# A change to a kernel

A Trainium2 kernel in raw Bass. Each change is traced through the code before it is run; then its result is given, and at the end why.

## The inputs

From the reference program:

~~~python
kernel_name = 'mk_vit_tower_d2_tok_img1024_r4_e45bf7'
~~~

The reference program's inputs, by name, type and shape:

~~~text
x: float32 [32, 3, 96, 96]
L0_tok_W_lin: float32 [256, 768]
L0_tok_b_lin: float32 [256]
L0_tok_class_token: float32 [1, 1, 256]
L0_tok_position_embeddings: float32 [1, 37, 256]
L0_attn_wq: float32 [16, 64, 256]
L0_attn_wk: float32 [16, 64, 256]
L0_attn_wv: float32 [16, 64, 256]
L0_attn_wo: float32 [256, 1024]
L0_ffn_w1: float32 [256, 1024]
L0_ffn_b1: float32 [1024]
L0_ffn_w2: float32 [1024, 256]
L0_ffn_b2: float32 [256]
L1_attn_Wq: float32 [256, 1024]
L1_attn_Wk: float32 [256, 1024]
L1_attn_Wv: float32 [256, 1024]
L1_attn_Wo: float32 [1024, 256]
L1_attn_bo: float32 [256]
L1_ffn_gate_weight: float32 [8, 256]
L1_ffn_w1: float32 [8, 1024, 256]
L1_ffn_b1: float32 [8, 1024]
L1_ffn_w2: float32 [8, 256, 1024]
L1_ffn_b2: float32 [8, 256]
~~~

## The kernel

This version passes the check below. Parts that the changes do not touch are left out, as marked.

~~~python
from contextlib import ExitStack
import concourse.bass as bass
from concourse import mybir
F32 = mybir.dt.float32
F32R = mybir.dt.float32r
BF16 = mybir.dt.bfloat16
I32 = mybir.dt.int32
ALU = mybir.AluOpType
ACT = mybir.ActivationFunctionType
AX_X = mybir.AxisListType.X
P = 128
B, C, IMG, PATCH = 32, 3, 96, 16
SIDE = IMG // PATCH
TOK = SIDE * SIDE + 1
D = 256
KD = D // P
KF = C * PATCH * PATCH // P
HEADS, DH = 16, 64
HD = HEADS * DH
KO = HD // P
FF = 1024
KH = FF // P
E = 8
TOPK = 4 * 256 * 6
NLOG = B * TOK * E
GI = 3
GW = GI * TOK + 1
MASK_ROWS = TOK + GI
NG = -(-B // GI)
NTOK = [min(GI, B - g * GI) * TOK for g in range(NG)]
T = (NG - 1) * GW + NTOK[-1]
GC = 3
CW = GC * GW
NC = -(-NG // GC)
CHUNKS = [(c * CW, min(CW, T - c * CW)) for c in range(NC)]
MW = 2 * -(-T // (2 * NC))
MCHUNKS = [(c * MW, min(MW, T - c * MW)) for c in range(NC)]
TM = GI * TOK
GROUPS = [list(range(c * GC, min((c + 1) * GC, NG))) for c in range(NC)]
QH = 4
UNITS = [(c, half, g) for c in range(NC) for half in range(2) for g in GROUPS[c]]
NUNIT = len(UNITS)
LAST = [max(u for u in range(NUNIT) if UNITS[u][0] == c) for c in range(NC)]
LN_ORDER = [(0, 0)] + [(i + n, j) for i in (0, 2) for c in range(NC) for n, j in ((0, c + 1), (1, c - 1))
                       if 0 <= j < NC] + [(1, NC - 1), (2, 0), (3, NC - 1)]
LN_ORDER.sort(key=lambda nc: (nc[0] // 2, 2 * (nc[1] - 1) + 4 * (nc[0] % 2) + nc[0] % 2))
EPS = 1e-5
UNIT = 256.0
MAGIC = 1.5 * 2.0 ** 23
KNOT = 64.0
MAGIC_F = MAGIC / KNOT
MAGIC_Y = MAGIC / UNIT
MAGIC_F_BITS = 0x48400000
KNOT_BITS = int(KNOT) - 1
BL = 32
BIG = 3.4028234663852886e38
S_POS = 0
S_CLS = S_POS + KD * TOK
S_BLIN = S_CLS + KD
S_BO = S_BLIN + KD
# ... lines 61 to 64 left out
S_GATE = S_B2M + KD * E
S_END = S_GATE + KD * E
SPLITS = 4
NP = KH * NC // 2
PIECE = KD * 1024
WSLOTS = 4
def vit_tower(nc, x, w_lin, weights, small, ident_in, mask_in, b1_in, out):
    with ExitStack() as ctx:
        def sb(name, shape, dt=F32):
            return ctx.enter_context(nc.sbuf_tensor(name, shape, dt))
        def sem(name):
            return ctx.enter_context(nc.semaphore(name))
# ... lines 77 to 101 left out
        mean_w = sb("mean_w", [P, P])
# ... lines 103 to 119 left out
        bank = {n: ctx.enter_context(nc.psum_tensor(n, [P, 512], F32))
                for n in ("D0", "D1", "S0", "S1", "T0", "T1", "O0", "O1")}
        BD = [bank["D0"], bank["D1"]]
        BS = [bank["S0"], bank["S1"]]
        BT = [bank["T0"], bank["T1"]]
        BO = [bank["O0"], bank["O1"]]
        BH = BD + BS
        BJ = BD + [BO[1]]
        BLN = BT[1]
# ... lines 129 to 140 left out
        dve_line = sem("dve_line")
# ... lines 142 to 146 left out
        h_set = sem("h_set")
# ... lines 148 to 204 left out
        FIRST_W = 1 + NC
        NSTART = FIRST_W + 2
        LATE_W = FIRST_W + 4
        NPIECE = FIRST_W + len(weights)
        W2_FF = FIRST_W + 5
        def past(i):
            return 1 if i > W2_FF else 0
        def ring(i):
            return i if i < 2 else i - 3 - past(i)
        def piece_split(i):
            if i >= LATE_W:
                return (dve_split, i - LATE_W + 1 - past(i))
            return (start_split, i + 1) if i < NSTART else (pool_split, i - NSTART + 1)
        def slot(j):
            return (j if j < 6 else j + 3) % WSLOTS
        def piece_place(i):
            if i == 0:
                return [wslot[:, WSLOTS - 1, k, 0:KF * D] for k in range(2)]
            if i < FIRST_W:
                c = i - 1
                return [hid[:, c % 2, k, 0:KF * CHUNKS[c][1]] for k in range(2)]
            return [wslot[:, slot(i - FIRST_W), k, :] for k in range(2)]
        def piece_raw(i):
            if 2 <= i <= 3:
                n = KF * CW
                return work[:, :, :].rearrange("p m n -> p (m n)")[:, (i - 2) * n:(i - 2) * n + piece_size(i)]
            if i == 4:
                return vbuf[:, :, :].rearrange("p s n -> p (s n)")[:, 0:piece_size(i)]
            return raw[:, ring(i) % 2, 0:piece_size(i)]
        def landed(eng, i):
            if 2 <= i <= 4:
                eng.wait_ge(patch_in[i - 2], 16)
            else:
                k = ring(i)
                eng.wait_ge(raw_in[k % 2], 16 * (k // 2 + 1))
        def x0_half(t, k):
            n = KF * CHUNKS[0][1] // 2
            return t[:, k * n:(k + 1) * n]
        def piece_size(i):
            return KF * D if i == 0 else KF * CHUNKS[i - 1][1] if i < FIRST_W else PIECE
        def place_free(i):
            if i < FIRST_W:
                return (emb_mm, KD * (i - 2)) if i >= 3 else None
            j = i - FIRST_W
            if j < WSLOTS - 1:
                return None
            return [(emb_mm, KD * NC),
                    (qk_mm[0], 16 * NC - 4), None, (qk_mm[0], 16 * NC), (v_mm[0], NUNIT), (out_mm[0], KD * NC),
                    (ff1_mm, KH * NC), (qk_mm[1], 16 * NC - 4), (qk_mm[1], 16 * NC), (v_mm[1], NUNIT),
                    (out_mm[1], KD * NC),
                    ][j - 3] if j < 14 else ((m1_mm, m2_mm)[j % 2], (KH, KD)[j % 2] * NC * ((j - 14) // 2 + 1))
        W_QKVO = [0, 6]
        W_FF, W_MOE = 4, 10
        def weight(j, k, width):
            return wslot[:, slot(j), k, :].rearrange("p (a n) -> p a n", n=width)
        def wait_weight(eng, j):
            eng.wait_ge(*piece_split(FIRST_W + j))
        def v_half(u):
            return vbuf[:, u // 2 % 2, u % 2 * 512:(u % 2 + 1) * 512]
        def cols(g):
            return slice(g * GW, g * GW + NTOK[g])
        def ff_bufs(p):
            w = CHUNKS[2 * p // KH][1]
            def pair(t, k):
                return t[:, 2 * k * CW:2 * (k + 1) * CW].rearrange("p (i n) -> p i n", i=2)
# ... lines 270 to 278 left out
        def ff_rows(p):
            c, m = 2 * p // KH, 2 * p % KH
            return work[:, KH * (c % 2) + m:KH * (c % 2) + m + 2, 0:CHUNKS[c][1]]
        def moe_add(pool, e, c, dc):
            a, w = MCHUNKS[c]
            j = (e * NC + c) * KD + dc
            pool.wait_ge(m_y, j + 1)
            if j >= KD * NC:
                pool.wait_ge(h_moe, j - KD * NC + 1)
            nc.gpsimd.tensor_tensor(h[:, dc, a:a + w], h[:, dc, a:a + w], moe_y(j)[:, 0:w],
                                    ALU.add).then_inc(h_moe, 1)
        def moe_first(pool, j):
            c, dc = j // KD, j % KD
            a, w = MCHUNKS[c]
            pool.wait_ge(gb_act, PLACE[0, c] + 1)
            pool.wait_ge(m_y, j + 1)
            y = moe_y0(j)[:, 0:w]
            nc.gpsimd.tensor_tensor(y, y, moe_gate(0, c)[:, 0:w], ALU.mult).then_inc(y0_gated, 1)
            pool.wait_ge(y0_gated, j + 1)
            nc.gpsimd.tensor_tensor(h[:, dc, a:a + w], h[:, dc, a:a + w], y, ALU.add).then_inc(h_moe, 1)
        GT_BATCH = [range(k, min(k + 4, NG)) for k in range(0, NG, 4)]
        SPREAD = [(e, c) for e in [1, 0] + list(range(2, E)) for c in range(NC)]
        PLACE = {ec: i for i, ec in enumerate(SPREAD)}
        def spread_at(e, c, m):
            if e == 1 and c == 2:
                return m
            return PLACE[e, m // 2] if e >= 2 and c == 1 and m % 2 else None
        def moe_y0(j):
            return vbuf[:, j // 3, j % 3 * CW:(j % 3 + 1) * CW] if j < 6 else probs[:, j - 6, 0:CW]
        def moe_hid(s, k):
            j, m, w = s // KH, s % KH, MCHUNKS[s // KH % NC][1]
            return hid[:, j % 2, k, m * CW:m * CW + w]
        def moe_g(s):
            return work[:, s % 4, :]
        def moe_y(j):
            return work[:, 4 + j % 4, :]
        def moe_gate(e, c):
            return work[:, 8 + (e % 2) * NC + c, :]
        def heads_out(k, c, half, a, nt):
            m = QH * half
            return hid[:, c % 2, k, :].rearrange("p (m n) -> p m n", n=CW)[:, m:m + QH, a:a + nt]
        def out_pair(nt):
            return BO[0][:, 0:QH * GW].rearrange("p (m n) -> p m n", n=GW)[:, :, 0:nt]
        def before(n, c):
            i = LN_ORDER.index((n, c))
            return LN_ORDER[i - 1] if i else None
        def tail_weight(l):
            return (FIRST_W + W_FF, FIRST_W + 6) if l == 0 else (FIRST_W + W_MOE, FIRST_W + W_MOE + 1)
        def place_in_half(u):
            c, half, g = UNITS[u]
            return GROUPS[c].index(g), len(GROUPS[c])
        def qk_blocks(u):
            if u >= NUNIT:
                return []
            c, half, g = UNITS[u]
            if half == 1 and c + 1 == NC:
                return []
            p, n = place_in_half(u)
            first = 16 * c + 8 * (half + 1)
            return list(range(first + 8 * p // n, first + 8 * (p + 1) // n))
        def out_due(u):
            return LAST.index(u - 2) if u - 2 in LAST else None
        def ln_due(l, u):
            if not 0 <= u < NUNIT:
                return None
            c, half, g = UNITS[u]
            n, chunk = 2 * l + half, c - 1 if half else c + 1
            return (n, chunk) if place_in_half(u)[0] == 0 and 0 <= chunk < NC else None
        def job_names():
            names = [("qk", i) for i in range(8)]
            for u in range(NUNIT + 2):
                if u < NUNIT:
                    names.append(("v", u))
                blocks = [("qk", i) for i in qk_blocks(u)]
                if out_due(u) is not None:
                    blocks = [("out", KD * out_due(u) + dc) for dc in range(KD)] + blocks
                names += blocks
            return {name: i for i, name in enumerate(names)}, names
        JOB, JOBS = job_names()
        def job_bank(kind, i):
            return BJ[JOB[kind, i] % 3]
        def job_bank_free(l, kind, i):
            j = JOB[kind, i] - 3
            if j < 0:
                if l == 0:
                    return (h_set, KD * (NC - 1) + j + 4) if j + 3 < KD else None
                return (ff_t, KH * NC + j) if j + 3 < KD else (ff2_ev, KD * NC)
            old, k = JOBS[j]
            return ({"qk": qk_act, "v": v_dve, "out": h_attn}[old][l], k + 1)
        def qk_row(i):
            half, k = i // 8 % 2, i % 8
            return KO * (k // QH) + QH * half + k % QH
# ... lines 371 to 407 left out
        def _(pool):
            nc.gpsimd.memset(mean_w[:, :], 1.0 / D).then_inc(consts, 1)
            nc.gpsimd.memset(c_eps[:, :], EPS).then_inc(consts, 1)
            nc.gpsimd.memset(one_r[:, :].bitcast(F32), 1.0).then_inc(consts, 1)
            nc.gpsimd.memset(b1r[:, :].bitcast(F32), 0.0).then_inc(consts, 1)
# ... lines 413 to 415 left out
            def split(i):
                pool.wait_ge(high_ready, i + 1 - past(i))
                high, low = piece_place(i)
                nc.gpsimd.tensor_tensor(low, piece_raw(i), high.bitcast(F32), ALU.subtract).then_inc(pool_split, 1)
            def normalise(l):
                for q in range(2 * NUNIT):
                    nt, k = NTOK[UNITS[q // 2][2]], QH * (q % 4)
                    pr = probs[0:nt, q % 4, :].rearrange("p (h n) -> p h n", h=QH)[:, :, 0:nt]
                    rb = rsum[0:nt, k:k + QH].rearrange("p (h n) -> p h n", n=1).to_broadcast([nt, QH, nt])
                    pool.wait_ge(s_inv[l], q + 1)
                    nc.gpsimd.tensor_tensor(pr, pr, rb, ALU.mult).then_inc(p_norm[l], 1)
            for i in range(NSTART, FIRST_W + W_FF):
                split(i)
            normalise(0)
            normalise(1)
            for e in range(1, E):
                for c in range(NC):
# ... lines 433 to 435 left out
                    for dc in range(KD):
                        moe_add(pool, e, c, dc)
        def split_products(pe, psum, w, xs, n, last_sem, between=None, first=True):
            k = 0
            for i in range(n):
                (wh, wl), (xh, xl) = w(i), xs(i)
                for a, b in ((wh, xh), (wh, xl), (wl, xh)):
                    mm = pe.matmul(psum, a, b, start=(first and k == 0), stop=(k == 3 * n - 1))
                    k += 1
                if between is not None and i == n // 2 - 1:
                    between()
            mm.then_inc(last_sem, 1)
        @block.tensor
        def _(pe):
            def hidden(slot, kk, a, w):
                return [hid[:, slot, k, kk * CW + a:kk * CW + a + w] for k in range(2)]
            def normed(kk, sl):
                return [xn[:, k, kk, sl] for k in range(2)]
            def embed(c, dc):
                a, w = CHUNKS[c]
                if dc == 0:
                    pe.wait_ge(*((x0_low, 1) if c == 0 else piece_split(1 + c)))
                if c >= 1:
                    pe.wait_ge(h_set, KD * (c - 1) + dc + 1)
                wl = [wslot[:, WSLOTS - 1, k, 0:KF * D].rearrange("p (a n) -> p a n", n=D) for k in range(2)]
                split_products(pe, BD[dc][:, 0:w],
                               lambda i: [t[:, i, dc * P:(dc + 1) * P] for t in wl],
                               lambda i: [hid[:, c % 2, k, i * w:(i + 1) * w] for k in range(2)],
                               KF, emb_mm,
                               between=(lambda: pe.wait_ge(*piece_split(1))) if c == 0 and dc == 0 else None)
            NORMED = [h_set, h_attn[0], h_ff, h_attn[1]]
            def mean(n, c):
                a, w = CHUNKS[c]
                pe.wait_ge(NORMED[n], KD * (c + 1))
                if before(n, c):
                    n0, c0 = before(n, c)
                    pe.wait_ge(ln_out[n0], c0 + 1)
                for k in range(KD):
                    mm = pe.matmul(BLN[:, 0:w], mean_w[:, :], h[:, k, a:a + w],
                                   start=(k == 0), stop=(k == KD - 1))
                mm.then_inc(ln_mean[n], 1)
            def variance(n, c):
                a, w = CHUNKS[c]
                pe.wait_ge(ln_sq[n], c + 1)
                for k in range(KD):
                    mm = pe.matmul(BLN[:, 0:w], mean_w[:, :], sq[:, k, 0:w],
                                   start=(k == 0), stop=(k == KD - 1))
                mm.then_inc(ln_var[n], 1)
            def attention(l, n):
                q_w, k_w, v_w, o_w = (W_QKVO[l] + i for i in range(4))
                def take_bank(kind, i):
                    if job_bank_free(l, kind, i):
                        pe.wait_ge(*job_bank_free(l, kind, i))
                def project_qk(i):
                    c, row = i // 16, qk_row(i)
                    a, w = CHUNKS[c]
                    wj = (q_w, k_w)[row // KO]
                    mc = row % KO
                    if i % 16 == 0:
                        pe.wait_ge(ln_out[n], c + 1)
                    if i < 8 and i % QH == 0:
                        wait_weight(pe, wj)
                    take_bank("qk", i)
                    split_products(pe, job_bank("qk", i)[:, 0:w],
                                   lambda k: [weight(wj, p, HD)[:, k, mc * P:(mc + 1) * P] for p in range(2)],
                                   lambda k: normed(k, slice(a, a + w)), KD, qk_mm[l])
                def project_v(u):
                    c, half, g = UNITS[u]
                    if u == 0:
                        wait_weight(pe, v_w)
                    take_bank("v", u)
                    split_products(pe, job_bank("v", u)[0:NTOK[g], :],
                                   lambda i: normed(i, cols(g)),
                                   lambda i: [weight(v_w, k, HD)[:, i, half * 512:(half + 1) * 512]
                                              for k in range(2)], KD, v_mm[l])
                def scores(u):
                    c, half, g = UNITS[u]
                    nt, a = NTOK[g], g * GW - CHUNKS[c][0]
                    if u == 0:
                        pe.wait_ge(masks, 2)
# ... lines 516 to 533 left out
                def transposes(q):
                    nt = NTOK[UNITS[q // 2][2]]
                    pe.wait_ge(p_norm[l], q + 1)
                    if q >= 1:
                        pe.wait_ge(t_dve[l], q)
                    for i in range(QH):
                        mm = pe.transpose(BT[0][0:nt, i * GW:i * GW + nt],
                                          probs[0:nt, q % 4, i * GW:i * GW + nt], ident[0:nt, 0:nt])
                    mm.then_inc(t_mm[l], 1)
                def values(u):
# ... lines 544 to 549 left out
                    for i in range(QH):
                        for r in range(2):
                            k = 2 * i + r
                            mm = pe.matmul(BO[0][r * DH:(r + 1) * DH, i * GW:i * GW + nt],
                                           v_half(u)[0:nt, k * DH:(k + 1) * DH],
                                           probsT[0:nt, r, i * GW:i * GW + nt], start=True, stop=True,
                                           skip_group_check=True)
                    mm.then_inc(o_mm[l], 1)
                def project_out(c, dc):
                    a, w = CHUNKS[c]
                    if c == 0 and dc == 0:
                        wait_weight(pe, o_w)
                    pe.wait_ge(o_low[l], LAST[c] + 1)
                    take_bank("out", KD * c + dc)
                    split_products(pe, job_bank("out", KD * c + dc)[:, 0:w],
                                   lambda i: [weight(o_w, k, D)[:, i, dc * P:(dc + 1) * P] for k in range(2)],
                                   lambda i: hidden(c % 2, i, 0, w), KO, out_mm[l])
                for i in range(8):
                    project_qk(i)
                for u in range(NUNIT + 2):
                    blocks, due = qk_blocks(u), out_due(u)
                    if u < NUNIT:
                        scores(u)
                    if 0 <= u - 1 < NUNIT:
                        transposes(2 * u - 2)
                    if u < NUNIT:
                        project_v(u)
                    if ln_due(l, u):
                        mean(*ln_due(l, u))
                    if 0 <= u - 1 < NUNIT:
                        transposes(2 * u - 1)
                    if due is not None:
                        project_out(due, 0)
                    else:
                        for i in blocks[:1]:
                            project_qk(i)
                    if 0 <= u - 1 < NUNIT:
                        values(u - 1)
                    if due is not None:
                        project_out(due, 1)
                    for i in blocks[0 if due is not None else 1:]:
                        project_qk(i)
                    if ln_due(l, u - 1):
                        variance(*ln_due(l, u - 1))
            pe.wait_ge(*piece_split(0))
            embed(0, 0)
            embed(0, 1)
            embed(1, 0)
            pe.wait_ge(consts, 1)
            mean(0, 0)
            embed(1, 1)
            variance(0, 0)
            for c in (2, 3):
                for dc in range(KD):
                    embed(c, dc)
            attention(0, 0)
            def ff_up(c):
                a, w = CHUNKS[c]
                pe.wait_ge(ln_out[1], c + 1)
                if c == 0:
                    wait_weight(pe, W_FF)
                for m in range(KH):
                    s = KH * c + m
                    if s >= 4:
                        pe.wait_ge(ff_t, s - 3)
                    elif s == 0:
                        pe.wait_ge(h_attn[0], KD * NC)
                        pe.wait_ge(b1_ready, 3)
                    pe.matmul(BH[s % 4][:, 0:w], b1r[:, m * P:(m + 1) * P], one_r[:, 0:1].to_broadcast([P, w]), start=True, stop=False)
                    split_products(pe, BH[s % 4][:, 0:w],
                                   lambda i: [weight(W_FF, k, FF)[:, i, m * P:(m + 1) * P] for k in range(2)],
                                   lambda i: normed(i, slice(a, a + w)), KD, ff1_mm, first=False)
                    if c == 0 and m == 1:
                        mean(1, 3)
                    if c == 0 and m == 3:
                        variance(1, 3)
                    if c >= 2 and m == 1:
                        ff_down(c - 2)
                    if c == 2 and m == KH - 1:
# ... lines 629 to 649 left out
            def router():
                pe.wait_ge(params, 5)
                for g in range(NG):
                    pe.wait_ge(ln_out[3], g // GC + 1)
                    split_products(pe, BO[0][0:NTOK[g], g * E:(g + 1) * E],
                                   lambda i: normed(i, cols(g)),
                                   lambda i: [gateR[:, k, i * E:(i + 1) * E] for k in range(2)], KD,
                                   log_mm)
            def sum_counts(i):
                pe.wait_ge(cnt_ready, i + 1)
                pe.matmul(BT[1][:, 0:1], mean_w[:, :], count[:, i % 2:i % 2 + 1], start=True,
                          stop=True).then_inc(cnt_mm, 1)
            def moe_up(e, c):
                a, w = MCHUNKS[c]
# ... lines 664 to 687 left out
            def turn_gates(b):
                if b >= 2:
                    pe.wait_ge(gt_ready, b - 1)
                for k, g in enumerate(GT_BATCH[b]):
                    for row in (0, DH):
                        mm = pe.matmul(BT[b % 2][row:row + E, k * GW:k * GW + TM],
                                       gates[0:TM, g * E:(g + 1) * E], ident[0:TM, 0:TM],
                                       start=True, stop=True, skip_group_check=True)
                mm.then_inc(gt_mm, 1)
            def spread_gate(i):
                e, c = SPREAD[i]
                a, w = MCHUNKS[c]
                if i == 0:
                    pe.wait_ge(gt_ready, len(GT_BATCH))
                    pe.wait_ge(gt_pick, 2)
                if i >= 2:
                    pe.wait_ge(gb_act, i - 1)
                pe.matmul(BT[i % 2][:, 0:w], pick[:, e:e + 1].to_broadcast([P, P]), gateT[:, a:a + w],
                          start=True, stop=True).then_inc(gb_mm, 1)
            def moe_down(e, c):
                a, w = MCHUNKS[c]
# ... lines 709 to 738 left out
        def _(act):
            def high_part(i):
                landed(act, i)
                if place_free(i):
                    act.wait_ge(*place_free(i))
                nc.scalar.activation(piece_place(i)[0], piece_raw(i), ACT.Copy).then_inc(high_ready, 1)
# ... lines 745 to 753 left out
            act.wait_ge(small_in, 16)
            def square(n, c):
                w = CHUNKS[c][1]
                act.wait_ge(ln_xc[n], c + 1)
                if before(n, c):
                    n0, c0 = before(n, c)
                    act.wait_ge(ln_var[n0], c0 + 1)
                nc.scalar.activation(sq[:, :, 0:w], xc[:, :, 0:w], ACT.Square).then_inc(ln_sq[n], 1)
            def inv_root(n, c):
                w = CHUNKS[c][1]
                act.wait_ge(ln_var[n], c + 1)
                if before(n, c):
                    n0, c0 = before(n, c)
                    act.wait_ge(ln_out[n0], c0 + 1)
                nc.scalar.activation(rt[:, 0:w], BLN[:, 0:w], ACT.Ln,
                                     bias=c_eps[:, 0:1]).then_inc(ln_ln[n], 1)
                act.wait_ge(ln_ln[n], c + 1)
                nc.scalar.activation(rs[:, 0:w], rt[:, 0:w], ACT.Exp, scale=-0.5).then_inc(ln_rs[n], 1)
            def attention(l):
                def move_q(i):
                    w, row = CHUNKS[i // 16][1], qk_row(i)
                    act.wait_ge(qk_mm[l], i + 1)
                    nc.scalar.activation(work[:, row, 0:w], job_bank("qk", i)[:, 0:w], ACT.Copy,
                                         scale=DH ** -0.5 if row < KO else 1.0).then_inc(qk_act[l], 1)
                def exps(q):
                    nt = NTOK[UNITS[q // 2][2]]
                    act.wait_ge(s_max[l], q + 1)
                    if q >= 4:
                        act.wait_ge(t_mm[l], q - 3)
                    for i in range(QH):
                        k = QH * (q % 4) + i
                        nc.scalar.activation(probs[0:nt, q % 4, i * GW:i * GW + nt],
                                             BS[q % 2][0:nt, i * GW:i * GW + nt], ACT.Exp,
                                             bias=negmax[0:nt, k:k + 1],
                                             accum_out=sums[0:nt, k:k + 1]).then_inc(s_exp[l], 1)
                def high_out(u):
                    c, half, g = UNITS[u]
                    nt, a = NTOK[g], g * GW - CHUNKS[c][0]
                    act.wait_ge(o_mm[l], u + 1)
                    if c >= 2:
                        act.wait_ge(out_mm[l], KD * (c - 1))
                    nc.scalar.activation(heads_out(0, c, half, a, nt), out_pair(nt),
                                         ACT.Copy).then_inc(o_high[l], 1)
                for i in range(8):
                    move_q(i)
                high_part(FIRST_W + W_QKVO[l] + 3)
                for u in range(NUNIT + 1):
                    blocks, due = qk_blocks(u), out_due(u)
                    if ln_due(l, u - 2):
                        inv_root(*ln_due(l, u - 2))
                    if u < NUNIT:
                        exps(2 * u)
                        exps(2 * u + 1)
                    n = 0 if due is not None else 1
                    for i in blocks[:n]:
                        move_q(i)
                    if u >= 1:
                        high_out(u - 1)
                    for i in blocks[n:]:
                        move_q(i)
                    if ln_due(l, u):
                        square(*ln_due(l, u))
                    if u in (NUNIT - 3, NUNIT - 2):
                        high_part(tail_weight(l)[u - (NUNIT - 3)])
            square(0, 0)
            high_part(4)
            inv_root(0, 0)
            high_part(FIRST_W)
            high_part(FIRST_W + 1)
            high_part(FIRST_W + 2)
            attention(0)
            def ff_load(s):
                v = ff_bufs(s // 2)[0][:, s % 2, :]
                act.wait_ge(ff1_mm, s + 1)
                if s // 2 >= 3:
                    act.wait_ge(ff_q, s // 2 - 2)
                nc.scalar.activation(v, BH[s % 4][:, 0:CHUNKS[s // KH][1]], ACT.Identity,
                                     bias=c_magic[:, 0:1], scale=UNIT).then_inc(ff_t, 1)
            def ff_knots(p):
                v, y1, y0 = ff_bufs(p)
                act.wait_ge(ff_knot, p + 1)
                if p >= 3:
                    act.wait_ge(ff_hid, 2 * (p - 2))
                nc.scalar.activation(y0, y1, ACT.Gelu, bias=c_knot0[:, 0:1], scale=1.0 / UNIT).then_inc(ff_y0, 1)
                act.wait_ge(ff_y0, p + 1)
                nc.scalar.activation(y1, y1, ACT.Gelu, bias=c_knot1[:, 0:1], scale=1.0 / UNIT).then_inc(ff_y1, 1)
            for p in range(-1, NP):
# ... lines 841 to 845 left out
                if p == -1:
                    square(1, 3)
                    inv_root(1, 3)
                if p in (KH, 3 * KH // 2):
# ... lines 850 to 856 left out
            def spread(i):
                e, c = SPREAD[i]
                w = MCHUNKS[c][1]
                act.wait_ge(gb_mm, i + 1)
                if e >= 2:
                    act.wait_ge(m_y, KD * ((e - 2) * NC + c + 1))
                nc.scalar.activation(moe_gate(e, c)[:, 0:w], BT[i % 2][:, 0:w], ACT.Copy).then_inc(gb_act, 1)
            for s in range(E * NC * KH):
                e, c, m = s // (NC * KH), s // KH % NC, s % KH
# ... lines 866 to 886 left out
        def _(dve):
            done = [0]
            def tick(ins):
                done[0] += 1
                ins.then_inc(dve_line, 1)
                return done[0]
            def link(ins):
                dve.wait_ge(dve_line, tick(ins))
            def low_part(i):
                dve.wait_ge(high_ready, i + 1)
                high, low = piece_place(i)
                nc.vector.tensor_tensor(low, piece_raw(i), high.bitcast(F32), ALU.subtract).then_inc(start_split, 1)
            def low_quarter(i, k):
                dve.wait_ge(high_ready, i + 1 - past(i))
                high, low = piece_place(i)
                sl = slice(k * PIECE // SPLITS, (k + 1) * PIECE // SPLITS)
                nc.vector.tensor_tensor(low[:, sl], piece_raw(i)[:, sl], high.bitcast(F32)[:, sl],
                                        ALU.subtract).then_inc(dve_split if k == SPLITS - 1 else dve_part, 1)
            def set_h(c):
                for dc in range(KD):
                    dve.wait_ge(emb_mm, KD * c + dc + 1)
                    for g in GROUPS[c]:
                        ni = NTOK[g] // TOK
                        a = g * GW - CHUNKS[c][0]
                        ins = nc.vector.tensor_tensor(
                            h[:, dc, cols(g)].rearrange("p (i n) -> p i n", n=TOK),
                            BD[dc][:, a:a + NTOK[g]].rearrange("p (i n) -> p i n", n=TOK),
                            addT[:, dc:dc + 1, :].to_broadcast([P, ni, TOK]), ALU.add)
                    ins.then_inc(h_set, 1)
            def center(n, c):
                a, w = CHUNKS[c]
                dve.wait_ge(ln_mean[n], c + 1)
                if before(n, c):
                    n0, c0 = before(n, c)
                    dve.wait_ge(ln_out[n0], c0 + 1)
                mean = BLN[:, 0:w].rearrange("p (a n) -> p a n", a=1).to_broadcast([P, KD, w])
                nc.vector.tensor_tensor(xc[:, :, 0:w], h[:, :, a:a + w], mean,
                                        ALU.subtract).then_inc(ln_xc[n], 1)
            def newton(n, c):
                w = CHUNKS[c][1]
                dve.wait_ge(ln_rs[n], c + 1)
                r, t = rs[:, 0:w], rt[:, 0:w]
                link(nc.vector.scalar_tensor_tensor(t, BLN[:, 0:w], EPS, r, ALU.add, ALU.mult))
                link(nc.vector.scalar_tensor_tensor(t, t, -0.5, r, ALU.mult, ALU.mult))
                return tick(nc.vector.scalar_tensor_tensor(r, t, 1.5, r, ALU.add, ALU.mult))
            def apply(n, c, root):
                a, w = CHUNKS[c]
                dve.wait_ge(dve_line, root)
                x2 = xc[:, :, 0:w]
                rb = rs[:, 0:w].rearrange("p (a n) -> p a n", a=1).to_broadcast([P, KD, w])
                link(nc.vector.tensor_tensor(x2, x2, rb, ALU.mult))
                link(nc.vector.tensor_copy(xn[:, 0, :, a:a + w], x2))
                nc.vector.tensor_tensor(xn[:, 1, :, a:a + w], x2, xn[:, 0, :, a:a + w].bitcast(F32),
                                        ALU.subtract).then_inc(ln_out[n], 1)
            def finish(n, c):
                apply(n, c, newton(n, c))
            def low_x0(k):
                dve.wait_ge(*((high_ready, 2) if k else (x0_high, 1)))
                high, low = piece_place(1)
                nc.vector.tensor_tensor(x0_half(low, k), x0_half(piece_raw(1), k), x0_half(high.bitcast(F32), k),
                                        ALU.subtract).then_inc(start_split if k else x0_low, 1)
            low_part(0)
            low_x0(0)
            low_x0(1)
            dve.wait_ge(small_in, 16)
            pos = prm[:, S_POS:S_CLS].rearrange("p (k n) -> p k n", k=KD)
            for k in range(KD):
                nc.vector.tensor_scalar(addT[:, k, 1:TOK], pos[:, k, 1:TOK], prm[:, S_BLIN + k:S_BLIN + k + 1],
                                        None, ALU.add).then_inc(params, 1)
            nc.vector.tensor_tensor(addT[:, :, 0], pos[:, :, 0], prm[:, S_CLS:S_BLIN], ALU.add).then_inc(params, 1)
            nc.vector.tensor_copy(gateR[:, 0, :], prm[:, S_GATE:S_END]).then_inc(params, 1)
            nc.vector.memset(pick[:, :].bitcast(F32), 0.0).then_inc(gt_pick, 1)
# ... lines 959 to 972 left out
            low_part(3)
            center(0, 0)
            set_h(1)
            low_part(4)
# ... lines 977 to 981 left out
            def clear_gaps():
                dve.wait_ge(emb_mm, KD * NC)
                nc.vector.memset(
                    hid[:, :, :, :].rearrange("p s k (m n) -> p (s k m) n", n=GW)[:, :, GW - 1:GW].bitcast(F32), 0.0)
            def prepare():
                dve.wait_ge(gt_pick, 1)
                for row in (0, DH):
                    ins = nc.vector.tensor_copy(pick[row:row + E, :], ident[row:row + E, row:row + E])
                ins.then_inc(gt_pick, 1)
                dve.wait_ge(consts, 7)
                for row in (0, BL):
                    nc.vector.tensor_copy(b1r[row:row + 1, :], b1row[row:row + 1, :]).then_inc(b1_ready, 1)
                dve.wait_ge(b1_ready, 2)
                low = b1r[BL:BL + 1, :]
                nc.vector.tensor_tensor(low, b1row[BL:BL + 1, :], low.bitcast(F32), ALU.subtract).then_inc(b1_ready, 1)
            def attention(l):
                def move_v(u):
                    c, half, g = UNITS[u]
                    dve.wait_ge(v_mm[l], u + 1)
                    if u >= 4:
                        dve.wait_ge(o_mm[l], u - 3)
                    nc.vector.tensor_copy(v_half(u)[0:NTOK[g], :], job_bank("v", u)[0:NTOK[g], :]).then_inc(v_dve[l], 1)
                def row_max(q):
                    nt = NTOK[UNITS[q // 2][2]]
                    dve.wait_ge(s_mm[l], q // 2 + 1)
                    k = QH * (q % 4)
                    nc.vector.tensor_reduce(
                        negmax[0:nt, k:k + QH],
                        BS[q % 2][0:nt, 0:QH * GW].rearrange("p (h n) -> p h n", h=QH)[:, :, 0:nt], AX_X, ALU.max,
                        negate=True).then_inc(s_max[l], 1)
                def invert_sums(q):
                    nt, k = NTOK[UNITS[q // 2][2]], QH * (q % 4)
                    dve.wait_ge(s_exp[l], QH * (q + 1))
                    nc.vector.reciprocal(rsum[0:nt, k:k + QH], sums[0:nt, k:k + QH]).then_inc(s_inv[l], 1)
                def move_t(q):
                    nt = NTOK[UNITS[q // 2][2]]
                    dve.wait_ge(t_mm[l], q + 1)
                    if q >= 2:
                        dve.wait_ge(o_mm[l], q // 2)
                    nc.vector.tensor_copy(
                        probsT[0:nt, q % 2, :].rearrange("p (h n) -> p h n", h=QH)[:, :, 0:nt],
                        BT[0][0:nt, 0:QH * GW].rearrange("p (h n) -> p h n", h=QH)[:, :, 0:nt],
                    ).then_inc(t_dve[l], 1)
                def low_out(u):
                    c, half, g = UNITS[u]
                    nt, a = NTOK[g], g * GW - CHUNKS[c][0]
                    dve.wait_ge(o_high[l], u + 1)
                    nc.vector.tensor_tensor(heads_out(1, c, half, a, nt), out_pair(nt),
                                            heads_out(0, c, half, a, nt).bitcast(F32),
                                            ALU.subtract).then_inc(o_low[l], 1)
                def add_out(c, dc):
                    a, w = CHUNKS[c]
                    dve.wait_ge(out_mm[l], KD * c + dc + 1)
                    ps = job_bank("out", KD * c + dc)
                    if l == 0:
                        ins = nc.vector.tensor_tensor(h[:, dc, a:a + w], ps[:, 0:w], h[:, dc, a:a + w], ALU.add)
                    else:
                        ins = nc.vector.scalar_tensor_tensor(
                            h[:, dc, a:a + w], ps[:, 0:w], prm[:, S_BO + dc:S_BO + dc + 1],
                            h[:, dc, a:a + w], ALU.add, ALU.add)
                    ins.then_inc(h_attn[l], 1)
                if l == 0:
                    clear_gaps()
                else:
                    for k in range(SPLITS):
                        low_quarter(FIRST_W + 8, k)
                for u in range(NUNIT + 2):
                    due = out_due(u)
                    if u < NUNIT:
                        row_max(2 * u)
                    if 0 <= u - 1 < NUNIT:
                        move_t(2 * u - 2)
                    if u < NUNIT:
                        row_max(2 * u + 1)
                    if u < NUNIT:
                        invert_sums(2 * u)
                    if 0 <= u - 1 < NUNIT:
                        move_t(2 * u - 1)
                    if u < NUNIT:
                        move_v(u)
                        invert_sums(2 * u + 1)
                    if due is not None:
                        add_out(due, 0)
                    if ln_due(l, u):
                        center(*ln_due(l, u))
                    if ln_due(l, u - 2):
                        root = newton(*ln_due(l, u - 2))
                    if 0 <= u - 1 < NUNIT:
                        low_out(u - 1)
                    if due is not None:
                        add_out(due, 1)
                    if ln_due(l, u - 2):
                        apply(*ln_due(l, u - 2), root)
                    if l == 0 and u == 4:
                        prepare()
                    if l == 1 and u in (1, 2):
                        for k in (2 * u - 2, 2 * u - 1):
                            low_quarter(FIRST_W + 9, k)
                    if u >= NUNIT - 2:
                        k = 2 * (u - (NUNIT - 2))
                        for k in (k, k + 1):
                            low_quarter(tail_weight(l)[k // SPLITS], k % SPLITS)
            attention(0)
            def ff_find(p):
                v, kn, y0 = ff_bufs(p)
                dve.wait_ge(ff_t, 2 * p + 2)
                if p >= 3:
                    dve.wait_ge(ff_lin, p - 2)
                nc.vector.tensor_scalar(kn.bitcast(I32), v.bitcast(I32), -1 - KNOT_BITS, None,
                                        ALU.bitwise_and).then_inc(ff_knot, 1)
            def ff_part(p):
                v, kn, y0 = ff_bufs(p)
                dve.wait_ge(ff_knot, p + 1)
                nc.vector.tensor_scalar(v.bitcast(I32), v.bitcast(I32), KNOT_BITS, MAGIC_F_BITS, ALU.bitwise_and,
                                        ALU.bitwise_or).then_inc(ff_frac, 1)
            def ff_slope(p):
                v, y1, y0 = ff_bufs(p)
                dve.wait_ge(ff_y1, p + 1)
                nc.vector.tensor_tensor(y1, y1, y0, ALU.subtract).then_inc(ff_dy, 1)
            def ff_line(p):
                v, dy, y0 = ff_bufs(p)
                dve.wait_ge(ff_dy, p + 1)
                dve.wait_ge(ff_frac, p + 1)
                nc.vector.scalar_tensor_tensor(v, v, MAGIC_F, dy, ALU.subtract, ALU.mult).then_inc(ff_lin, 1)
            def ff_sum(p):
                v, dy, y0 = ff_bufs(p)
                dve.wait_ge(ff_lin, p + 1)
                nc.vector.tensor_tensor(y0, y0, v, ALU.add).then_inc(ff_q, 1)
            def ff_round(p):
                v, dy, y0 = ff_bufs(p)
                dve.wait_ge(ff_q, p + 1)
                c = 2 * p // KH
                if c >= 2:
                    dve.wait_ge(ff2_mm, KD * (c - 1))
                nc.vector.tensor_scalar(ff_rows(p), y0, MAGIC_Y, MAGIC_Y, ALU.add, ALU.subtract).then_inc(ff_hid, 2)
            def ff_out(c):
                a, w = CHUNKS[c]
                for dc in range(KD):
                    dve.wait_ge(ff2_mm, KD * c + dc + 1)
                    t = rt[:, 0:w]
                    nc.vector.tensor_scalar(t, BO[dc][:, 0:w], prm[:, S_B2F + dc:S_B2F + dc + 1], MAGIC_Y, ALU.add,
                                            ALU.add).then_inc(ff2_ev, 1)
                    dve.wait_ge(ff2_ev, KD * c + dc + 1)
                    nc.vector.scalar_tensor_tensor(h[:, dc, a:a + w], t, MAGIC_Y, h[:, dc, a:a + w], ALU.subtract,
                                                   ALU.add).then_inc(h_ff, 1)
                    dve.wait_ge(h_ff, KD * c + dc + 1)
            for p in range(NP + 2):
# ... lines 1129 to 1152 left out
            center(3, 3)
            dve.wait_ge(o_mm[1], NUNIT)
            nc.vector.memset(gateT[:, :].bitcast(F32), 0.0).then_inc(gt_zero, 1)
            dve.wait_ge(gt_zero, 1)
            for t, value in ((logits, BIG), (keys, BIG), (gates, 0.0)):
                last = tick(nc.vector.memset(t, value))
            dve.wait_ge(dve_line, last)
            full = (NG - 1) * E
            def start_search():
                dve.wait_ge(log_mm, NG)
                link(nc.vector.tensor_copy(logits[0:NTOK[0], 0:full], BO[0][0:NTOK[0], 0:full]))
                link(nc.vector.tensor_copy(logits[0:NTOK[-1], full:], BO[0][0:NTOK[-1], full:NG * E]))
                link(nc.vector.memset(found[:, :], 0))
            def search(i):
                if i > 0:
                    judge(i - 1)
                if i == 32:
                    return
                if i > 0:
                    bit = 31 - i
                    link(nc.vector.tensor_scalar(tryb[:, :], found[:, :], 1 << bit, None, ALU.bitwise_or))
                src, than = (logits, 0.0) if i == 0 else (keys, tryb[:, 0:1].bitcast(F32))
                nc.vector.tensor_scalar(below, src[:, :], than, None, ALU.is_lt, ALU.add,
                                        accum_out=count[:, i % 2:i % 2 + 1]).then_inc(cnt_ready, 1)
# ... lines 1177 to 1192 left out
            def gate():
                link(nc.vector.tensor_scalar(kth[:, :], found[:, :].bitcast(F32), sign[:, 0:1], None, ALU.mult))
                link(nc.vector.scalar_tensor_tensor(gates[0:NTOK[0], 0:full], logits[0:NTOK[0], 0:full],
                                                    kth[0:NTOK[0], 0:1], logits[0:NTOK[0], 0:full],
                                                    ALU.is_ge, ALU.mult))
                nc.vector.scalar_tensor_tensor(gates[0:NTOK[-1], full:], logits[0:NTOK[-1], full:],
                                               kth[0:NTOK[-1], 0:1], logits[0:NTOK[-1], full:],
                                               ALU.is_ge, ALU.mult).then_inc(gates_ready, 1)
            def keep_gates(b):
                dve.wait_ge(gt_mm, b + 1)
                n, a = len(GT_BATCH[b]), GT_BATCH[b][0] * GW
                def tokens(t, rows, a):
                    return t[rows, a:a + n * GW].rearrange("p (g n) -> p g n", n=GW)[:, :, 0:TM]
                for row in (0, DH):
                    rows = slice(row, row + E)
                    nc.vector.tensor_copy(tokens(gateT, rows, a), tokens(BT[b % 2], rows, 0)).then_inc(gt_high, 1)
                dve.wait_ge(gt_high, 2 * b + 2)
                low = tokens(gateT, slice(DH, DH + E), a)
                nc.vector.tensor_tensor(low, tokens(BT[b % 2], slice(DH, DH + E), 0), low.bitcast(F32),
                                        ALU.subtract).then_inc(gt_ready, 1)
            def moe_low(s):
                w = MCHUNKS[s // KH % NC][1]
                dve.wait_ge(m_gelu, s + 1)
                dve.wait_ge(m_high, s + 1)
                nc.vector.tensor_tensor(moe_hid(s, 1), moe_g(s)[:, 0:w], moe_hid(s, 0).bitcast(F32),
                                        ALU.subtract).then_inc(m_hid, 1)
            def moe_out(e, c):
                for dc in range(KD):
                    moe_out1(e, c, dc)
            def moe_out1(e, c, dc):
# ... lines 1223 to 1225 left out
                if e == 0:
                    nc.vector.tensor_scalar(moe_y0(j)[:, 0:w], BO[dc][:, 0:w],
                                            prm[:, S_B2M + dc * E:S_B2M + dc * E + 1], None,
                                            ALU.add).then_inc(m_y, 1)
                    return
                dve.wait_ge(gb_act, PLACE[e, c] + 1)
                if j >= KD * NC + 4:
                    dve.wait_ge(h_moe, j - 3)
                nc.vector.scalar_tensor_tensor(
                    moe_y(j)[:, 0:w], BO[dc][:, 0:w], prm[:, S_B2M + dc * E + e:S_B2M + dc * E + e + 1],
                    moe_gate(e, c)[:, 0:w], ALU.add, ALU.mult).then_inc(m_y, 1)
            steps = [(e, c) for e in range(E) for c in range(NC)]
            for s in range(E * NC * KH):
# ... lines 1239 to 1271 left out
    def rows(a):
        k = a.shape[0] // P
        return a.reshape(k, P, -1).transpose(1, 0, 2).reshape(P, -1)
# ... lines 1275 to 1305 left out
def kernel(**inputs):
# ... lines 1307 to 1311 left out
    args = {n: nc.dram_tensor(n, a.shape, F32, kind="ExternalInput").ap() for n, a in arrays.items()}
    out = nc.dram_tensor("out", (P, KD, T), F32, kind="ExternalOutput").ap()
# ... lines 1314 to 1321 left out
~~~

## The check

Each version is built for the chip and then run in the instruction-level simulator with its race detector on. The run must end, and the outputs must be finite and agree with the reference within bounds. A version can fail by a data race, a semaphore race, a deadlock, NaN or inf, wrong values, a read of memory that it has not written, or a refusal by the build. The simulator fills memory that was never written with NaN and refuses most reads of bytes that still belong to an earlier tile.

## Change 1, to the kernel above

~~~diff
--- before.py
+++ after.py
@@ -481,6 +481,9 @@
                     mm = pe.matmul(BLN[:, 0:w], mean_w[:, :], sq[:, k, 0:w],
                                    start=(k == 0), stop=(k == KD - 1))
                 mm.then_inc(ln_var[n], 1)
+            def keep_busy(n):
+                for _ in range(n):
+                    pe.matmul(BT[1][:, CW:CW + P], mean_w[:, :], mean_w[:, :], start=True, stop=True)
             def attention(l, n):
                 q_w, k_w, v_w, o_w = (W_QKVO[l] + i for i in range(4))
                 def take_bank(kind, i):
@@ -565,6 +568,8 @@
                                    lambda i: [weight(o_w, k, D)[:, i, dc * P:(dc + 1) * P] for k in range(2)],
                                    lambda i: hidden(c % 2, i, 0, w), KO, out_mm[l])
                 for i in range(8):
+                    if l == 0 and i == QH:
+                        keep_busy(12)
                     project_qk(i)
                 for u in range(NUNIT + 2):
                     blocks, due = qk_blocks(u), out_due(u)
@@ -574,10 +579,14 @@
                         transposes(2 * u - 2)
                     if u < NUNIT:
                         project_v(u)
-                    if ln_due(l, u):
-                        mean(*ln_due(l, u))
+                    if u == NUNIT:
+                        keep_busy(6)
                     if 0 <= u - 1 < NUNIT:
                         transposes(2 * u - 1)
+                    if u == NUNIT + 1:
+                        keep_busy(5)
+                    elif u > 0 and due is None and not blocks:
+                        keep_busy(4)
                     if due is not None:
                         project_out(due, 0)
                     else:
@@ -591,6 +600,8 @@
                         project_qk(i)
                     if ln_due(l, u - 1):
                         variance(*ln_due(l, u - 1))
+                    if ln_due(l, u):
+                        mean(*ln_due(l, u))
             pe.wait_ge(*piece_split(0))
             embed(0, 0)
             embed(0, 1)
@@ -804,6 +815,8 @@
                     if u < NUNIT:
                         exps(2 * u)
                         exps(2 * u + 1)
+                    if ln_due(l, u - 1):
+                        square(*ln_due(l, u - 1))
                     n = 0 if due is not None else 1
                     for i in blocks[:n]:
                         move_q(i)
@@ -811,8 +824,6 @@
                         high_out(u - 1)
                     for i in blocks[n:]:
                         move_q(i)
-                    if ln_due(l, u):
-                        square(*ln_due(l, u))
                     if u in (NUNIT - 3, NUNIT - 2):
                         high_part(tail_weight(l)[u - (NUNIT - 3)])
             square(0, 0)
@@ -922,24 +933,20 @@
                 mean = BLN[:, 0:w].rearrange("p (a n) -> p a n", a=1).to_broadcast([P, KD, w])
                 nc.vector.tensor_tensor(xc[:, :, 0:w], h[:, :, a:a + w], mean,
                                         ALU.subtract).then_inc(ln_xc[n], 1)
-            def newton(n, c):
-                w = CHUNKS[c][1]
+            def finish(n, c):
+                a, w = CHUNKS[c]
                 dve.wait_ge(ln_rs[n], c + 1)
                 r, t = rs[:, 0:w], rt[:, 0:w]
-                link(nc.vector.scalar_tensor_tensor(t, BLN[:, 0:w], EPS, r, ALU.add, ALU.mult))
-                link(nc.vector.scalar_tensor_tensor(t, t, -0.5, r, ALU.mult, ALU.mult))
-                return tick(nc.vector.scalar_tensor_tensor(r, t, 1.5, r, ALU.add, ALU.mult))
-            def apply(n, c, root):
-                a, w = CHUNKS[c]
-                dve.wait_ge(dve_line, root)
+                link(nc.vector.tensor_tensor(t, r, r, ALU.mult))
+                link(nc.vector.scalar_tensor_tensor(t, BLN[:, 0:w], EPS, t, ALU.add, ALU.mult))
+                link(nc.vector.tensor_scalar(t, t, -0.5, 1.5, ALU.mult, ALU.add))
+                link(nc.vector.tensor_tensor(r, t, r, ALU.mult))
                 x2 = xc[:, :, 0:w]
                 rb = rs[:, 0:w].rearrange("p (a n) -> p a n", a=1).to_broadcast([P, KD, w])
                 link(nc.vector.tensor_tensor(x2, x2, rb, ALU.mult))
                 link(nc.vector.tensor_copy(xn[:, 0, :, a:a + w], x2))
                 nc.vector.tensor_tensor(xn[:, 1, :, a:a + w], x2, xn[:, 0, :, a:a + w].bitcast(F32),
                                         ALU.subtract).then_inc(ln_out[n], 1)
-            def finish(n, c):
-                apply(n, c, newton(n, c))
             def low_x0(k):
                 dve.wait_ge(*((high_ready, 2) if k else (x0_high, 1)))
                 high, low = piece_place(1)
@@ -1053,6 +1060,8 @@
                         move_t(2 * u - 2)
                     if u < NUNIT:
                         row_max(2 * u + 1)
+                    if ln_due(l, u - 1):
+                        center(*ln_due(l, u - 1))
                     if u < NUNIT:
                         invert_sums(2 * u)
                     if 0 <= u - 1 < NUNIT:
@@ -1062,16 +1071,12 @@
                         invert_sums(2 * u + 1)
                     if due is not None:
                         add_out(due, 0)
-                    if ln_due(l, u):
-                        center(*ln_due(l, u))
-                    if ln_due(l, u - 2):
-                        root = newton(*ln_due(l, u - 2))
                     if 0 <= u - 1 < NUNIT:
                         low_out(u - 1)
                     if due is not None:
                         add_out(due, 1)
                     if ln_due(l, u - 2):
-                        apply(*ln_due(l, u - 2), root)
+                        finish(*ln_due(l, u - 2))
                     if l == 0 and u == 4:
                         prepare()
                     if l == 1 and u in (1, 2):
~~~

### Trace

1. Hunks in order.
- New `keep_busy(n)`: n matmuls with `start=True` into `BT[1][:, CW:CW + P]`, no wait, no semaphore. `BLN = BT[1]`.
- `keep_busy(12)` before `project_qk(4)` for `l == 0`.
- PE loop: `mean` leaves the middle of trip u; `keep_busy(6)`, `(5)`, `(4)` are added on late trips.
- PE loop: `mean(ln_due(l, u))` now ends trip u, after `variance`.
- ScalarE (two hunks): `square` moves from the end of trip u to trip u+1, after `exps`.
- VectorE: `newton` and `apply` merge into `finish`; uses `rs`, `rt`, `BLN`, `xc`, `xn`, `dve_line`, `ln_out`.
- VectorE: `center` moves to trip u+1, after `row_max`.
- VectorE (last hunk): the old `center` and `newton` calls go; `finish` runs at the end of trip u+2.

2. Constants. TOK=37, GW=112, NG=11, CW=336, NC=4, groups of 3,3,3,2, NUNIT=22, LAST=[5,11,17,21]. `keep_busy` writes columns 336:464 of 512, inside bank T1 and disjoint from the norm columns `0:w`. The output is fp32 PSUM, the operands fp32 SBUF. `mean_w` is set on Pool and `pe.wait_ge(consts, 1)` stands before all calls.
Halves start at u=0,3,6,9,12,15,18,20. `ln_due` for l=0: u=0 (0,1); u=6 (0,2); u=9 (1,0); u=12 (0,3); u=15 (1,1); u=20 (1,2); none at 3 and 18. For l=1 the same with n=2,3.

3. Which trips call `keep_busy`. `qk_blocks(u)` is empty for c=3, half=1 (u=20,21) and for u>=22. At u=18: first=56, n=2, blocks 56..59, not empty. `out_due` is set at u=7,13,19,23. So u=20: 4; u=21: 4; u=22: 6, then 4; u=23: 5.

4. The rule for T1. The Trainium skill, page "PSUM — Partial Sum Buffer", states that two engines on one bank and quadrant at once collide even on disjoint columns, so the guard is per bank. `keep_busy` covers all 128 partitions, as do the reads `BLN[:, 0:w]`. Each call is therefore tested against the norm's readers of T1: `center`, `inv_root`, `finish`.

5. `keep_busy(12)`. Earlier readers belong to norm (0,0). `project_qk(0)` has `if i % 16 == 0: pe.wait_ge(ln_out[n], c + 1)`, so `ln_out[0] >= 1` precedes it. That increment ends `finish(0,0)`, whose `BLN` read is linked, and which waits `ln_rs`, itself behind the `Ln` read through `ln_ln`. `center` precedes through `ln_xc`, `ln_sq`, `ln_var`. The call of `finish(0,0)` is left out, but the increment sits only in `finish`. The next reader, `center(0,1)`, waits `ln_mean` from a later matmul, and matmuls complete in program order. Both sides are ordered.

6. u=20, `keep_busy(4)`. The previous norm (1,1) has `mean` at PE u=15 and `finish` at the end of VectorE trip 17. PE `transposes(38)` waits `t_dve >= 38`, which is `move_t(37)` in VectorE trip 19, after that `finish`; its `BLN` read completed at the `link`. `mean(1,2)` now comes later, at the end of PE trip 20. Nothing reads T1 in this window.

7. u=21, `keep_busy(4)`. PE order: `scores(21)`, `transposes(40)`, `project_v(21)`, `transposes(41)`, `keep_busy(4)`, `values(20)`, `variance(1,2)`. VectorE trip 21 begins: `row_max(42)`, `move_t(40)`, `row_max(43)`, `center(1,2)`, `invert_sums(42)`, `move_t(41)`, `move_v(21)`.
Is `center(1,2)`, which reads `mean = BLN[:, 0:w]`, ordered against those four matmuls? The PE waits before them:
- `transposes(41)`: `p_norm >= 42` follows `invert_sums(41)` in VectorE trip 20; `t_dve >= 41` is `move_t(40)`, which stands before `center`.
- `project_v(21)`: `take_bank` waits for the job three earlier. The jobs run v19, out4, out5, qk60..63, v20, v21, so v21 waits on qk62, a ScalarE move of trip 19.
- `scores` is partly left out; it produces what `row_max(42)` needs, ahead of `center`, so it cannot wait on `center` without deadlock.
None lies after `center`. In the other direction, `center` waits `ln_mean[1] >= 3` and `ln_out[n0]`, and earlier on the queue `t_mm >= 41` (`transposes(40)`) and `s_mm >= 22`; all these increments come before `keep_busy`, which has no increment of its own. The first VectorE wait past it is in `move_t(42)`, a trip later. A TensorE write and a VectorE read of bank T1 are unordered on every schedule: a bank conflict.

8. u=22. `variance(1,2)` ends PE trip 21. ScalarE trip 22 begins with `inv_root(ln_due(l, 20))`, reading `BLN[:, 0:w]` after `ln_var`. PE trip 22 runs `transposes(42)`, then `keep_busy(6)`. `transposes(42)` waits `p_norm >= 43` (from `exps(42)`, ScalarE trip 21) and `t_dve >= 42` (`move_t(41)`, trip 21); neither follows `inv_root`. `transposes(43)` waits `p_norm >= 44` and `move_t(42)`, again not after it. So both calls at u=22 are unordered against the `Ln` read: a second conflict on T1.

9. u=23, `keep_busy(5)`. `finish(1,2)` ends VectorE trip 22 and reads `BLN`. PE has passed `values(21)` (waits left out) and no printed wait for `ln_out[1]` >= 3 comes before `keep_busy(5)`; `project_out(3,0)` and its `o_low` wait come after. A third candidate.

10. Does the reordering deadlock before u=21? For a norm due at u: PE `mean` ends trip u; `center` is in VectorE trip u+1 after `row_max(2u+3)`, which needs `scores(u+1)`, issued after `mean`. `square` follows `exps(2u+3)` in ScalarE trip u+1 and waits `ln_xc`; `center` needs nothing from that trip beyond earlier work. `variance` ends PE trip u+1, `inv_root` opens ScalarE trip u+2, `finish` ends VectorE trip u+2.
- `mean(1,0)` at u=9 waits `h_attn[0] >= 2` (`add_out` in trip 7) and the `ln_out` of (0,2), due 6, finished in trip 8. `mean(0,3)` at 12 waits (1,0), finished in trip 11.
- `project_qk(16)` at u=3 waits `ln_out[0] >= 2`, from `finish(0,1)` at the end of VectorE trip 2. That trip needs `scores(2)`, `transposes(3)`, `project_v(2)`, `values(1)`, all in PE trip 2, before the block at u=3.
No cycle appears in the printed lines.

11. `finish` arithmetic. t=r², t=(var+EPS)·r², t=-0.5t+1.5, r=t·r. The old form gave (-0.5·(var+EPS)·r²+1.5)·r, the same Newton step. Each step is followed by `link`, and only one input comes from PSUM. The dropped `dve.wait_ge(dve_line, root)` is replaced by the `link` on the write of `r`. Reuse of `rt`, `rs`, `xc` stays behind the `ln_out[n0]` waits in `inv_root` and `center`; `sq` behind `ln_var[n0]` in `square`.

12. Written-bits. `start=True` clears the bits of the whole bank, not the data. `mean` and `variance` issue their two matmuls back to back, with no `keep_busy` between, so the sums and the readable data survive.

13. Weighing. Values, operands and waits hold. The first fault met is step 7: `keep_busy(4)` at l=0, u=21 writes bank T1 while `center(1,2)` may read it, with no semaphore either way; steps 8 and 9 repeat it. The columns are disjoint, so the outcome depends on the conflict being judged per bank. The forecast is a data race in the form of a PSUM bank conflict.

Verdict before the run: it fails with a data race (chance of passing: 27 in 100).

### Result

The version failed with a data race.

~~~text
PsumBankConflict: PSUM bank conflict (core 0): PE WRITE(T1) and the earlier DVE READ(T1) both use PSUM bank 5, partitions 0-31, and nothing orders them: the earlier instruction is DVE instruction #277 and engine PE is only synchronized with DVE instructions through #275.
Prior Instruction I-11204 : DVE TensorTensor wait:S[ln_out1]>=2 out=[dt.float32@xc_set:[[672, 128], [1, 672]]] in=[dt.float32@h_set+672:[[2388, 128], [1194, 2], [1, 336]], dt.float32@T1_set:[[512, 128], [0, 2], [1, 336]]] op=AluOpType.subtract  update:S[ln_xc1]++1
Current Instruction I-2226 :  PE Matmult out=[dt.float32@T1_set+336:[[512, 128], [1, 128]]] in=[dt.float32@mean_w_set:[[128, 128], [1, 128]], dt.float32@mean_w_set:[[128, 128], [1, 128]]] start_tensor_calc=True stop_tensor_calc=True tile_size=(128, 128) tile_position=(0, 0) 
~~~

## Trying a fix

Step 7 found this fault: the PE write at `T1_set+336` is `keep_busy(4)` at u=21, and DVE #277, waiting `ln_out1` >= 2, is `center(1,2)`; PE is synchronized only through #275. Steps 8 and 9 name the siblings. A bank free of norm readers is needed: that of out6, free after `qk_act` >= 64.

~~~diff
--- before.py
+++ after.py
@@ -482,7 +482,7 @@
                                    start=(k == 0), stop=(k == KD - 1))
                 mm.then_inc(ln_var[n], 1)
-            def keep_busy(n):
+            def keep_busy(n, target=BT[1]):
                 for _ in range(n):
-                    pe.matmul(BT[1][:, CW:CW + P], mean_w[:, :], mean_w[:, :], start=True, stop=True)
+                    pe.matmul(target[:, CW:CW + P], mean_w[:, :], mean_w[:, :], start=True, stop=True)
             def attention(l, n):
                 q_w, k_w, v_w, o_w = (W_QKVO[l] + i for i in range(4))
@@ -490,4 +490,8 @@
                     if job_bank_free(l, kind, i):
                         pe.wait_ge(*job_bank_free(l, kind, i))
+                def keep_busy_late(n):
+                    last_out = KD * (NC - 1)
+                    take_bank("out", last_out)
+                    keep_busy(n, job_bank("out", last_out))
                 def project_qk(i):
                     c, row = i // 16, qk_row(i)
@@ -581,11 +585,11 @@
                         project_v(u)
                     if u == NUNIT:
-                        keep_busy(6)
+                        keep_busy_late(6)
                     if 0 <= u - 1 < NUNIT:
                         transposes(2 * u - 1)
                     if u == NUNIT + 1:
-                        keep_busy(5)
+                        keep_busy_late(5)
                     elif u > 0 and due is None and not blocks:
-                        keep_busy(4)
+                        keep_busy_late(4)
                     if due is not None:
                         project_out(due, 0)
~~~

The last jobs run qk63, v20, v21, out6, so v20 and v21 use the other two job banks and only qk63's move reads this one before out6. That move is in ScalarE trip 19 and needs nothing from PE trip 20, so the added wait closes no cycle. `project_out(3,0)` restarts the bank afterwards. The first call, `keep_busy(12)`, stays ordered on T1. The risk left is the rounding of the merged Newton step in the router's selection, or a left-out line. Chance of passing: 86 in 100.

The patched version passed the check.

The patched version passed; it was not run on a chip. The late `keep_busy` calls now write a job bank after its last reader's move, so the patch cures the fault and keeps every filler matmul. At u=20 PE already waits for `qk_act` >= 64. `keep_busy(12)` still writes T1, resting on step 5 and, there, on a left-out call. No run tested a late call alone.

## Why change 1 failed

The deciding rule comes from the Trainium skill, "PSUM — Partial Sum Buffer": two engines must be ordered per bank and quadrant, even on disjoint columns. Before the change the printed attention-phase writers of T1 were `mean` and `variance`, guarded by `ln_out` and `ln_sq`. On a chip, an actual overlap raises `PSUM_COLLISION` and can give `center` a wrong mean.

The trace in hindsight. The forecast was right. Step 7 decided it, naming the pair and the wait on `move_t(40)`, two VectorE instructions before `center`. One clause of step 7 is false: "The first VectorE wait past it is in `move_t(42)`, a trip later". `low_out(20)` in trip 21 waits `o_high >= 21`, which follows `values(20)`, issued after `keep_busy(4)`; it still comes after `center`, so the finding stands. Step 9 is inexact in saying that `finish(1,2)` ends VectorE trip 22: two `low_quarter` calls follow it, which does not change that step's finding. The general form in step 10, that `finish` ends VectorE trip u+2, is inexact in the same place and as harmless. The result settles the doubt of step 13: the conflict is judged per bank. Steps 5, 7 and 9 rested partly on left-out lines (the call of `finish(0,0)`, `scores`, `values`). The conflicts of steps 8 and 9 were not run to a report; in the patched version the calls at u=20 to 23 no longer write T1, and `keep_busy(12)` still does, ordered as step 5 has it.

To carry over. When filler matmuls are added into unused columns of a PSUM bank, list every ScalarE and VectorE read or write of that bank, at any column, in the quadrants that the fillers cover, and find the waits that order each call against each such access, using the positions after any reordering in the same change.
